# A change to a kernel

A Trainium2 kernel in raw Bass. Each change is traced through the code before it is run; then its result is given, and at the end why.

## The inputs

From the reference program:

~~~python
kernel_name = 'mk_perceiver_d2_seqx_r8_4fb63a'
~~~

The reference program's inputs, by name, type and shape:

~~~text
x: float32 [4, 128, 128]
ctx_1024: float32 [4, 2048, 128]
mask_BxS2_bk1: bool [4, 2048]
L0_xattn_Wq: float32 [128, 128]
L0_xattn_bq: float32 [128]
L0_xattn_Wk: float32 [128, 128]
L0_xattn_bk: float32 [128]
L0_xattn_Wv: float32 [128, 128]
L0_xattn_bv: float32 [128]
L0_xattn_Wo: float32 [128, 128]
L0_xattn_bo: float32 [128]
L0_attn_ln_w: float32 [128]
L0_attn_ln_b: float32 [128]
L0_attn_qkv_w: float32 [384, 128]
L0_attn_qkv_b: float32 [384]
L0_attn_out_w: float32 [128, 128]
L0_attn_out_b: float32 [128]
L0_ffn_wqkv: float32 [2, 128, 1536]
L0_ffn_q_scale: float32 [2, 64]
L0_ffn_k_scale: float32 [2, 64]
L0_ffn_wo: float32 [2, 512, 128]
L0_ffn_ln_g: float32 [2, 128]
L0_ffn_ln_b: float32 [2, 128]
L0_ffn_w1: float32 [2, 128, 682]
L0_ffn_b1: float32 [2, 682]
L0_ffn_w2: float32 [2, 341, 128]
L0_ffn_b2: float32 [2, 128]
L1_xattn_Wq: float32 [128, 128]
L1_xattn_bq: float32 [128]
L1_xattn_Wk: float32 [128, 128]
L1_xattn_bk: float32 [128]
L1_xattn_Wv: float32 [128, 128]
L1_xattn_bv: float32 [128]
L1_xattn_Wo: float32 [128, 128]
L1_xattn_bo: float32 [128]
L1_attn_W_spin: float32 [128, 128]
L1_attn_b_spin: float32 [128]
L1_attn_W_global: float32 [128, 128]
L1_attn_W_J: float32 [128, 128]
L1_attn_beta: float32 [1]
L1_ffn_gate_w: float32 [128, 8]
L1_ffn_sh_gate: float32 [128, 256]
L1_ffn_sh_up: float32 [128, 256]
L1_ffn_sh_down: float32 [256, 128]
L1_ffn_rt_gate: float32 [8, 128, 256]
L1_ffn_rt_up: float32 [8, 128, 256]
L1_ffn_rt_down: float32 [8, 256, 128]
~~~

## The kernel

This version passes the check below. Parts that the changes do not touch are left out, as marked.

~~~python
import concourse.bass as bass
from concourse import mybir
from contextlib import ExitStack
F32 = mybir.dt.float32
BF16 = mybir.dt.bfloat16
U8 = mybir.dt.uint8
U32 = mybir.dt.uint32
ALU = mybir.AluOpType
ACT = mybir.ActivationFunctionType
AX = mybir.AxisListType
P = 128
B = 4
D = 128
H = 16
HD = D // H
CTX = 2048
TILES = CTX // P
# ... lines 18 to 21 left out
VW = HD + 1
HALF_ROWS = 64
SPECIAL = 4
PART_K = (0, 0, 1, 1, 2, 0)
PART_Q = (0, 1, 0, 1, 0, 2)
STACK = len(PART_K) * HD
# ... lines 28 to 49 left out
E = 8
# ... lines 51 to 77 left out
MIDDLE_PE = """
    o_turn_sums:01@7 a_turn_qk:00@4 o_turn:01@7 a_turn_qk:01@0 a_scores:01@2 o_out:01@6 a_scores:00@4 a_scores:02@0
# ... lines 80 to 89 left out
    f_turn_qk:12@2 f_scores:13@0 c_turn:00@7 c_query:00@7 f_scores:12@2 c_stack:00@6 c_stack:01@7 c_max:00@4 f_turn_p:13@0
    c_max:01@4 c_max:02@0 f_weigh:13@7 f_turn_p:12@2 f_out:13@6 f_weigh:12@7 c_max:03@4 f_out:12@6 g_shift:11@7 c_max:04@0
    c_stack:02@6 c_max:05@4 c_max:06@0 g_turn:11@7 c_max:07@2 g_last:11@7 g_wide:11@4 c_stack:03@6 c_max:08@2 g_down:11@6
    c_row:00@7
"""
MIDDLE_ACT = """
    a_norm:00 o_sums:01 a_qkT:00 o_rows:01 a_qkT:01 a_exp:01 a_exp:00 a_exp:02 a_exp:03 a_sums:00 a_sums:01 a_outT:00
# ... lines 97 to 102 left out
    c_take:00 f_exp:12 c_take:01 f_oT:13 f_oT:12 c_take:02 g_rows:11 g_gelu2:11 g_gelu:11 c_take:03 c_rows_taken:00
"""
MIDDLE_DVE = """
    a_inv:00 a_unit:00 a_unit:01 o_attend:01 o_add:01 a_stats:01 a_once:01 a_apply:01 a_attend:00 a_attend:01 a_add:00
# ... lines 107 to 113 left out
    f_prob:13 c_taken:00 f_probT:13 f_prob:12 c_taken:01 f_probT:12 f_add:13 c_taken:02 c_taken:03 f_add:12 g_stats:11
    c_taken:04 g_apply:11 c_taken:05 c_taken:06 c_taken:07 g_act2:11 g_act:11 c_taken:08 g_add:11 end:11
# ... lines 116 to 123 left out
BESIDE = {
    "PE": {(2, 9): "o_turn:00", (2, 11): "o_out:00", (3, 3): "a_turn:00", (3, 23): "a_qkv:00", (3, 27): "a_qkv:01",
# ... lines 126 to 128 left out
           (6, 21): "s_pair:00", (6, 24): "s_scores:00", (6, 31): "s_turn_p:00", (7, 2): "s_field:00", (7, 10): "m_turn:00",
           (7, 12): "m_logits:00", (7, 18): "m_turn_xs:00", (7, 20): "e_mask:00"},
    "ACT": {(2, 9): "o_rows:00", (3, 3): "a_rows:00", (3, 24): "a_square:00", (3, 28): "a_square:01",
            (4, 5): "c_rows:01", (4, 11): "c_take:04", (4, 13): "c_take:05", (4, 14): "c_take:06", (4, 17): "c_take:07",
            (6, 9): "p_rows:00", (6, 16): "s_rows:00", (6, 18): "s_spinT:00", (6, 21): "s_pairT:00", (6, 25): "s_exp:00",
            (6, 31): "s_probsT:00", (7, 4): "s_tanh:00", (7, 10): "m_rows:00", (7, 14): "m_tanh:00", (7, 18): "m_xs_rows:00"},
    "DVE": {(2, 11): "o_add:00", (2, 12): "a_stats:00", (3, 0): "a_apply:00", (3, 1): "a_once:00", (3, 23): "a_bias:00",
            (3, 27): "a_bias:01", (3, 28): "a_length:00", (3, 30): "a_length:01",
            (4, 1): "c_stats:01", (4, 3): "c_apply:01", (4, 9): "c_split:01",
            (6, 11): "p_add:00", (6, 12): "s_stats:00", (6, 14): "s_apply:00", (6, 19): "s_tok:00", (6, 20): "s_mean:00",
            (6, 24): "s_max:00", (6, 28): "s_prob:00", (7, 2): "s_sum:00", (7, 6): "m_stats:00", (7, 8): "m_apply:00",
            (7, 12): "m_best:00", (7, 13): "m_route:00", (7, 16): "m_scaled:00", (7, 20): "e_rows:00"},
}
POOL_FIRST, POOL_NEXT, POOL_LAST, POOL_AFTER = "a_rstd:00", "a_res:00 a_values:00 a_values:01", "c_rstd:01", "c_qexp:02 c_qexp:03"
POOL_END = "s_rstd:00 m_rstd:00 s_rstd:01 m_rstd:01"
END_PE = """
    e_up:00@1 e_up:01@2 e_up:02@3 p_turn:01@5 e_down:00@0 p_out:01@6 e_mask:01@4 e_down:01@0 e_up:03@1 e_down:02@0
    e_up:04@2 s_turn:01@7 e_mask:02@4 e_down:03@0 s_spin:01@5 s_token:01@6 s_pair:01@7 e_up:05@3 s_scores:01@5 e_down:04@0
# ... lines 147 to 158 stand in the diff
    e_silu:06 s_probsT:01 e_silu:07 e_silu:08 s_tanh:01 e_silu:09 e_silu:010 e_silu:011 m_rows:01 e_silu:012 m_tanh:01
    m_xs_rows:01 e_silu:013 e_silu:014 e_silu:015 e_silu:016 e_silu:017 e_silu:10 e_silu:11 e_silu:12 e_silu:13 e_silu:14
    e_silu:15 e_silu:16 e_silu:17 e_silu:18 e_silu:19 e_silu:110 e_silu:111 e_silu:112 e_silu:113 e_silu:114 e_silu:115
    e_silu:116 e_silu:117
"""
END_DVE = """
# ... lines 165 to 171 stand in the diff
RELEASED_BY = {"a_turn": "a_rows", "a_qkv": "a_bias", "a_turn_qk": "a_qkT", "a_scores": "a_exp", "a_weigh": "a_sums",
               "a_turn_sums": "a_attend", "a_turn_out": "a_outT", "a_out": "a_add", "f_turn": "f_hT", "f_qk": "f_rot",
               "f_val": "f_values", "f_turn_qk": "f_qkT", "f_scores": "f_exp", "f_turn_p": "f_probT", "f_weigh": "f_oT",
               "f_out": "f_add", "g_shift": "g_stats", "g_turn": "g_rows", "g_wide": "g_act", "g_last": "g_act2",
               "g_down": "g_add", "o_weigh": "o_sums", "o_turn_sums": "o_attend", "o_turn": "o_rows", "o_out": "o_add",
               "p_turn": "p_rows", "p_out": "p_add", "s_turn": "s_rows", "s_spin": "s_spinT", "s_token": "s_tok",
               "s_pair": "s_pairT", "s_scores": "s_exp", "s_turn_p": "s_probsT", "s_field": "s_sum", "m_turn": "m_rows",
               "m_logits": "m_best", "m_turn_xs": "m_xs_rows", "e_mask": "e_rows", "e_up": "e_act",
# ... lines 180 to 185 stand in the diff
        kind, rest = word.split(":")
        found.append((kind, int(rest[0]), int(rest.split("@")[0][1:])))
    return found
MIDDLE = {"PE": pieces_of(MIDDLE_PE), "ACT": pieces_of(MIDDLE_ACT), "DVE": pieces_of(MIDDLE_DVE), "POOL": pieces_of(MIDDLE_POOL)}
END = {"PE": pieces_of(END_PE), "ACT": pieces_of(END_ACT), "DVE": pieces_of(END_DVE)}
def beside(engine, n, k):
    return pieces_of(BESIDE[engine].get((n, k), ""))
def in_order(engine):
    if engine == "POOL":
        return pieces_of(f"{POOL_FIRST} {POOL_NEXT} {MIDDLE_POOL} {POOL_LAST} {POOL_AFTER} {POOL_END}")
    first, last = [[p for n in batches for k in range(STEPS) for p in beside(engine, n, k)]
                   for batches in ((B - 2, B - 1), range(B, 2 * B))]
    return first + MIDDLE[engine] + last + END[engine]
def middle_counts():
    counts = {}
    for engine in MIDDLE:
        so_far = {}
        for piece in in_order(engine):
            if piece[0] in CROSS_KINDS:
# ... lines 205 to 208 left out
    counts["o_sums", 0, 1] = ("sums_ready", B)
    counts["o_turn_sums", 0, 1] = ("sumsT_psum", B)
    counts["o_attend", 0, 1] = ("attended", B)
    for m in range(MAXES_FIRST[1]):
        counts["c_max", 0, m] = ("x_psum", STEPS * B + m + 1)
        counts["c_taken", 0, m] = ("max_taken", STEPS * B + m + 1)
    counts["c_row", 0, 0] = ("r_psum", 4 * B + 1)
    counts["c_rows_taken", 0, 0] = ("max_rows_ready", 4 * B + 1)
    return counts
def middle_banks(table, owner):
    banks, before = {}, {}
    for word, piece in zip(table.split(), pieces_of(table)):
# ... lines 221 to 223 left out
        before[piece] = [] if piece[0] == "e_down" else sorted({owner[b] for b in own if b in owner})
# ... lines 225 to 230 left out
MID_BANK.update(END_BANK)
MID_BEFORE.update(END_BEFORE)
# ... lines 233 to 241 left out
    banks, before, owner = {}, {}, {}
# ... lines 243 to 245 left out
        before[what] = [owner[b] for b in own if b in owner]
# ... lines 247 to 280 left out
MID_BANK.update({what: BANK_OF[what][0] for what in IN_STEPS})
for m in range(MAXES_FIRST[1]):
    BANK_OF["X", B, m] = [MID_BANK["c_max", 0, m], MID_BANK["c_max", 0, m] + 1]
BANK_OF["R", B, 0] = [MID_BANK["c_row", 0, 0]]
BANK_OF["A", B - 1, 0] = [MID_BANK["o_turn_sums", 0, 1]]
# ... lines 286 to 292 left out
def perceiver(nc, a, out):
    ctx = ExitStack()
    with ctx:
# ... lines 296 to 300 left out
        def sem(name):
            if name not in sems:
                sems[name] = ctx.enter_context(nc.semaphore(name))
            return sems[name]
# ... lines 305 to 315 left out
        vones = sb("vones", [P, 2, TILES, H, VW])
# ... lines 317 to 320 left out
        row_init = q_both[0:SPECIAL, 1, 4:8, :, :].rearrange("d j b q -> d (j b q)")
# ... lines 322 to 326 left out
        neg_part = sb("neg_part", [P, 4, 4])
# ... lines 328 to 358 left out
        hT = sb("hT", [P, B, P])
# ... lines 360 to 365 left out
        xn2 = sb("xn2", [P, B, D])
# ... lines 367 to 375 left out
        value_space = vones[:, 1, :, :, :].rearrange("p t h w -> p (t h w)")
# ... lines 377 to 380 left out
        ps = ctx.enter_context(nc.psum_tensor("ps", [P, 8, BANK], F32))
        OB, XB = 6, 7
        k_twice = nc.dram_tensor("k_twice", (2, H, 2, HD, CTX), BF16, kind="Internal").ap()
        k_once = nc.dram_tensor("k_once", (2, H, 2, HD, CTX), BF16, kind="Internal").ap()
# ... lines 385 to 439 left out
        s_T, s_tok, s_eT, s_probs, s_probsT, s_meanrows, m_xs, m_xsT = [
            space[:, B * P * i:B * P * (i + 1)].rearrange("p (b n) -> p b n", b=B) for space in end_space[0:2] for i in range(4)]
        halves = [end_space[2][:, 2 * P * i:2 * P * (i + 1)] for i in range(8)]
        m_xe, m_silu, m_act = halves[0:2], halves[2:5], halves[5:8]
        s_mean = sb("s_mean", [P, B])
        s_max = sb("s_max", [P, B])
# ... lines 446 to 456 left out
        MU = 2 * E + 2
        def unit_before(g, k, count):
            at = MU * g + k - count
            return (at // MU, at % MU) if at >= 0 else None
        def unit_expert(k):
            return E if k < 2 else (k - 2) // 2
        def unit_weights(k):
            e, half = unit_expert(k), k % 2
            cols = slice(half * P, (half + 1) * P)
            if e < E:
                return gate_up[:, 0, e, cols], gate_up[:, 1, e, cols], down[:, e, half, :]
            return sh_gate_up[:, 0, cols], sh_gate_up[:, 1, cols], sh_down[:, half, :]
        def done(kind, l, i):
            name, count = COUNT_OF[kind, l, i]
            return sem(name), count
# ... lines 472 to 475 left out
        def both(g):
            return slice(2 * g, 2 * g + 2)
        def pe_middle0(pe, keep_clock, free_banks, turn_sums, max_chunk, max_rows):
# ... lines 479 to 489 left out
            def o_turn_sums(l, g):
                free("o_turn_sums", l, g)
# ... lines 492 to 522 left out
            def c_max(l, m):
                free("c_max", l, m)
                max_chunk(B, m, 1)
                max_chunk(B, m, 0)
            def c_row(l, i):
                free("c_row", l, i)
                max_rows(B, i)
            def a_turn(l, g):
                bank = free("a_turn", l, g)
                pe.wait_ge(*done("a_apply", l, g))
                turn(xn2, g, bank).then_inc(signal("a_turn", l, g), 1)
# ... lines 534 to 538 left out
            def a_turn_qk(l, b):
                bank = free("a_turn_qk", l, b)
                pe.wait_ge(*done("a_unit", l, b))
                for i in range(2):
                    for s in range(4):
                        lo = i * D + s * HD
                        last = pe.transpose(ps[0:104, bank + i, s * P:(s + 1) * P], a_qk[:, b, lo:lo + 104], ident[:, :])
                last.then_inc(signal("a_turn_qk", l, b), 1)
            def a_scores(l, u):
# ... lines 548 to 550 left out
                for s in range(4):
                    for i in range(2):
                        rows = slice(32 * (2 * half + i), 32 * (2 * half + i) + HD)
# ... lines 554 to 590 left out
            def f_qk_(l, b):
# ... lines 592 to 594 left out
                for i in range(2):
                    last = pe.matmul(ps[:, bank + i, :], hT[:, b, :], wqkvf[l][:, i * INNER:(i + 1) * INNER], start=True, stop=True)
                last.then_inc(signal("f_qk", l, b), 1)
            def f_val(l, b):
# ... lines 599 to 601 left out
                pe.matmul(ps[:, bank, :], hT[:, b, :], wqkvf[l][:, 2 * INNER:3 * INNER], start=True, stop=True)\
# ... lines 603 to 609 left out
            def f_scores(l, b):
# ... lines 611 to 614 left out
                for c in range(2):
                    pe.matmul(ps[:, bank + c, :].rearrange("p (a k) -> p a k", a=4), ident_bf[:, :], mask,
                              start=True, stop=False, skip_group_check=True)
                for i in range(4):
                    for c in range(2):
                        rows = slice(FD * c, FD * c + FD)
                        last = pe.matmul(ps[:, bank + c, i * P:(i + 1) * P], f_qkT[b][rows, i, :], f_qkT[b][rows, 4 + i, :],
                                         start=False, stop=(i == 3), skip_group_check=True)
# ... lines 623 to 677 left out
            work = {"a_turn": a_turn, "a_qkv": a_qkv_, "a_turn_qk": a_turn_qk, "a_scores": a_scores, "a_weigh": a_weigh,
# ... lines 679 to 681 left out
                    "o_turn_sums": o_turn_sums, "o_turn": o_turn, "o_out": o_out, "c_turn": c_turn, "c_query": c_query,
                    "c_stack": c_stack, "c_max": c_max, "c_row": c_row}
# ... lines 684 to 694 left out
            def s_turn(l, g):
                bank = free("s_turn", l, g)
                pe.wait_ge(*done("s_apply", l, g))
# ... lines 698 to 724 left out
            def s_field(l, g):
                bank = free("s_field", l, g)
                pe.wait_ge(*done("s_probsT", l, g))
                pe.wait_ge(*done("s_tok", l, g))
                pe.wait_ge(*done("s_mean", l, g))
                for b in pair(g):
                    field = ps[:, bank, b % 2 * P:(b % 2 + 1) * P]
                    pe.matmul(field, s_probsT[:, b, :], s_tok[:, b, :], start=True, stop=False)
# ... lines 733 to 744 left out
            def m_turn_xs(l, g):
                bank = free("m_turn_xs", l, g)
                pe.wait_ge(*done("m_scaled", l, g))
                turn(m_xs, g, bank).then_inc(signal("m_turn_xs", l, g), 1)
            def e_mask(g, e):
                bank = free("e_mask", g, e)
                pe.wait_ge(*done("m_route", 0, g))
                for b in pair(g):
                    last = pe.matmul(ps[:, bank, b % 2 * P:(b % 2 + 1) * P], spread(m_hot[:, b, e:e + 1], 1, P), ident_bf[:, :],
                                     start=True, stop=True)
                last.then_inc(signal("e_mask", g, e), 1)
            def e_up(g, k):
                bank = free("e_up", g, k)
                e = unit_expert(k)
                pe.wait_ge(*(done("e_rows", g, e) if e < E else done("m_rows", 0, g)))
                gate, up, _ = unit_weights(k)
                src = m_xe[e % 2] if e < E else flat(xnT[:, both(g), :])
                pe.matmul(ps[:, bank, 0:2 * P], gate, src, start=True, stop=True)
                pe.matmul(ps[:, bank, 2 * P:4 * P], up, src, start=True, stop=True).then_inc(signal("e_up", g, k), 1)
# ... lines 764 to 771 stand in the diff
                         "m_turn_xs": m_turn_xs, "e_mask": e_mask, "e_up": e_up, "e_down": e_down})
            def end():
                pe.wait_ge(sem("max_taken"), 2 * STEPS * B)
                pe.wait_ge(sem("e_taken"), 4 * STEPS * B)
                pe.wait_ge(*done("m_xs_rows", 0, 0))
                pe.wait_ge(*done("e_rows", 0, 0))
                pe.wait_ge(sem("w_e"), loads["w_e"])
                for kind, l, i in END["PE"]:
                    work[kind](l, i)
            def between():
                pe.wait_ge(sem("max_taken"), STEPS * B)
                pe.wait_ge(sem("e_taken"), 2 * STEPS * B)
                pe.wait_ge(sem("v_ready"), 4 * (B + 1))
                pe.wait_ge(sem("k_evacuated"), 4 * (B + 1))
                pe.wait_ge(sem("max_rows_ready"), 4 * B)
                pe.wait_ge(*done("a_bias", 0, 1))
                pe.wait_ge(*done("a_rows", 0, 0))
                keep_clock(0, KEEP["middle"])
                for kind, l, i in MIDDLE["PE"]:
                    work[kind](l, i)
                for kind, l, i in MID_LAST:
                    pe.wait_ge(*done(RELEASED_BY[kind], l, i))
            return work, between, end
        def act_middle0(act, copy, take_sums, take_max_rows):
# ... lines 796 to 800 left out
            def o_sums(l, g):
# ... lines 802 to 816 left out
            def c_rows_taken(l, i):
# ... lines 818 to 833 left out
            def a_exp(l, u):
# ... lines 835 to 838 left out
                act.activation(a_probs[b][half].rearrange("p i s q -> p (i s q)"), wide_bank("a_scores", l, u), ACT.Exp,
                               scale=HD ** 0.5).then_inc(signal("a_exp", l, u), 1)
# ... lines 841 to 846 left out
            def f_hT(l, g):
                act.wait_ge(*done("f_turn", l, g))
                rows = two(MID_BANK["f_turn", l, g])
                copy(hT[0:64, both(g), :], rows[0:64])
                copy(hT[64:P, both(g), 1:P], rows[64:P, :, 0:P - 1]).then_inc(signal("f_hT", l, g), 1)
# ... lines 852 to 890 left out
            work = {"a_rows": a_rows, "a_square": a_square, "a_norm": a_norm_, "a_qkT": a_qkT_, "a_exp": a_exp, "a_sums": a_sums_,
                    "a_outT": a_outT, "f_hT": f_hT, "f_square": f_square, "f_values": f_values, "f_norm": f_norm_,
                    "f_qkT": f_qkT_, "f_exp": f_exp, "f_oT": f_oT_, "g_rows": g_rows, "g_gelu": g_gelu, "g_gelu2": g_gelu2,
                    "o_sums": o_sums, "o_rows": o_rows, "c_rows": c_rows, "c_take": c_take, "c_rows_taken": c_rows_taken}
# ... lines 895 to 910 left out
            def s_exp(l, g):
                act.wait_ge(*done("s_max", l, g))
# ... lines 913 to 919 left out
            def s_tanh(l, g):
                act.wait_ge(*done("s_sum", l, g))
                act.activation(xn2[:, both(g), :], ytmp[:, both(g), :], ACT.Tanh, scale=beta[:, :]).then_inc(signal("s_tanh", l, g), 1)
# ... lines 923 to 931 left out
            def e_silu(g, k):
                act.wait_ge(*done("e_up", g, k))
                if unit_before(g, k, 3):
                    act.wait_ge(*done("e_act", *unit_before(g, k, 3)))
                act.activation(m_silu[k % 3], ps[:, MID_BANK["e_up", g, k], 0:2 * P], ACT.Silu).then_inc(signal("e_silu", g, k), 1)
            work.update({"p_rows": p_rows, "s_rows": s_rows, "s_spinT": s_spinT, "s_pairT": s_pairT, "s_exp": s_exp,
                         "s_probsT": s_probsT_, "s_tanh": s_tanh, "m_rows": m_rows, "m_tanh": m_tanh_, "m_xs_rows": m_xs_rows,
                         "e_silu": e_silu})
            def end():
                for kind, l, i in END["ACT"]:
                    work[kind](l, i)
            def between():
                for kind, l, i in MIDDLE["ACT"]:
                    work[kind](l, i)
            return work, between, end
# ... lines 947 to 950 left out
        def dve_middle0(dve, link, attend, take_max):
# ... lines 952 to 962 left out
            def o_attend(l, g):
                attend(B - 1)
            def o_add(l, g):
                dve.wait_ge(*done("o_out", l, g))
                dve.wait_ge(sem("x_biased"), 1)
                dve.tensor_tensor(x[:, both(g), :], xn2[:, both(g), :], two("o_out", l, g), ALU.add).then_inc(signal("o_add", l, g), 1)
            def c_stats(l, g):
                dve.wait_ge(*done("end", 1, g))
                mean_and_var(x, g)
                dve.tensor_scalar(veps[:, both(g)], meanvar[:, both(g), 1], 1e-5, None, ALU.add).then_inc(signal("c_stats", l, g), 1)
# ... lines 973 to 975 left out
            def c_split(l, g):
# ... lines 977 to 981 left out
                dve.tensor_scalar(rests[0], src, bx[1]["q"][:, :], None, ALU.add)
                link(dve.tensor_scalar(parts[0], src, bx[1]["q"][:, :], None, ALU.add))
# ... lines 984 to 986 left out
            def c_taken(l, m):
                take_max(B, m)
            def a_stats(l, g):
                dve.wait_ge(*done("o_add", l, g))
                mean_and_var(x, g)
                dve.tensor_scalar(veps2[:, 1, both(g)], meanvar[:, both(g), 1], 1e-5, None, ALU.add)
                dve.tensor_scalar(veps2[:, 0, both(g)], meanvar[:, both(g), 1], 1 + 1e-5, 1e-10, ALU.mult, ALU.add)\
                   .then_inc(signal("a_stats", l, g), 1)
            def a_apply(l, g):
                dve.wait_ge(*done("a_rstd", l, g))
                normal(xn2, x, rstd2[:, 0, :], g).then_inc(signal("a_apply", l, g), 1)
# ... lines 998 to 1000 left out
            def a_bias(l, b):
                dve.wait_ge(sem("w_later"), loads["w_later"])
                dve.wait_ge(*done("a_qkv", l, b))
                dve.tensor_tensor(a_qkv[b], ps[:, MID_BANK["a_qkv", l, b], 0:3 * D], bqkv0[:, :], ALU.add)\
                   .then_inc(signal("a_bias", l, b), 1)
            def a_length(l, b):
                dve.wait_ge(*done("a_square", l, b))
                dve.tensor_reduce(a_ss[:, b, :], a_sq[b].rearrange("p (h d) -> p h d", d=HD), AX.X, ALU.add)\
# ... lines 1009 to 1012 left out
            def a_unit(l, b):
                dve.wait_ge(*done("a_inv", l, b // 2))
                dve.tensor_tensor(a_qk[:, b, :].rearrange("p (h d) -> p h d", d=HD),
                                  a_qkv[b][:, 0:2 * D].rearrange("p (h d) -> p h d", d=HD),
                                  wide(a_inv[:, b, :], HD), ALU.mult).then_inc(signal("a_unit", l, b), 1)
            def a_attend(l, b):
                dve.wait_ge(*done("a_turn_sums", l, b))
                sumsT = ps[:, MID_BANK["a_turn_sums", l, b], :].rearrange("p (h w) -> p h w", w=32)
                link(dve.reciprocal(a_rden[:, b, :], sumsT[:, :, HD]))
                dve.tensor_tensor(attn_tok[:, b, :].rearrange("p (h d) -> p h d", d=HD), sumsT[:, :, 0:HD],
                                  wide(a_rden[:, b, :], HD), ALU.mult).then_inc(signal("a_attend", l, b), 1)
            def a_add(l, g):
                dve.wait_ge(*done("a_res", l, g))
                dve.wait_ge(*done("a_out", l, g))
                dve.tensor_tensor(x[:, both(g), :], xres[:, both(g), :], two("a_out", l, g), ALU.add).then_inc(signal("a_add", l, g), 1)
            def two(kind, l, g):
                return ps[:, MID_BANK[kind, l, g], 0:2 * D].rearrange("p (b d) -> p b d", b=2)
            def f_stats(l, g):
                dve.wait_ge(*done("a_add", l, g))
                mean_and_var(x, g)
                dve.tensor_scalar(veps[:, both(g)], meanvar[:, both(g), 1], 1e-5, None, ALU.add).then_inc(signal("f_stats", l, g), 1)
# ... lines 1034 to 1036 left out
            def f_length(l, b):
                dve.wait_ge(*done("f_square", l, b))
                dve.tensor_reduce(f_ss[:, b, :], f_sq[:, b, :].rearrange("p (h d) -> p h d", d=FD), AX.X, ALU.add)\
# ... lines 1040 to 1074 left out
            def f_add(l, b):
                dve.wait_ge(*done("f_out", l, b))
                dve.tensor_tensor(y[:, b, :], y[:, b, :], ps[:, MID_BANK["f_out", l, b], 0:D], ALU.add).then_inc(signal("f_add", l, b), 1)
            def g_stats(l, g):
# ... lines 1079 to 1083 left out
                dve.tensor_scalar(veps[:, both(g)], meanvar[:, both(g), 1], 1e-5, None, ALU.add).then_inc(signal("g_stats", l, g), 1)
# ... lines 1085 to 1087 left out
            def activated(l, g, m, bank):
                rows = slice(0, HT[m])
                return dve.scalar_tensor_tensor(f_act[g][m][rows, :], ps[rows, bank, 0:2 * P], b1f[rows, l, 0, m:m + 1],
                                                f_gelu[g][m][rows, :], ALU.add, ALU.mult)
# ... lines 1092 to 1099 left out
            def g_add(l, g):
                dve.wait_ge(*done("g_res", l, g))
                dve.wait_ge(*done("g_down", l, g))
                dve.tensor_tensor(y[:, both(g), :], ytmp[:, both(g), :], two("g_down", l, g), ALU.add).then_inc(signal("g_add", l, g), 1)
            def end(l, g):
                dve.wait_ge(*done("g_add", l, g))
                dve.tensor_tensor(x[:, both(g), :], x[:, both(g), :], y[:, both(g), :], ALU.add).then_inc(signal("end", l, g), 1)
            work = {"a_stats": a_stats, "a_apply": a_apply, "a_once": a_once, "a_bias": a_bias, "a_length": a_length,
# ... lines 1108 to 1111 left out
                    "o_attend": o_attend, "o_add": o_add, "c_stats": c_stats, "c_apply": c_apply, "c_split": c_split,
                    "c_taken": c_taken}
            def p_add(l, g):
                dve.wait_ge(*done("p_out", l, g))
                dve.wait_ge(sem("x_biased"), 2)
                dve.tensor_tensor(x[:, both(g), :], xn2[:, both(g), :], two("p_out", l, g), ALU.add).then_inc(signal("p_add", l, g), 1)
            def s_stats(l, g):
                dve.wait_ge(*done("p_add", l, g))
                mean_and_var(x, g)
                dve.tensor_scalar(veps[:, both(g)], meanvar[:, both(g), 1], 1e-5, None, ALU.add).then_inc(signal("s_stats", l, g), 1)
            def s_apply(l, g):
                dve.wait_ge(*done("s_rstd", l, g))
                normal(xn, x, rstd, g).then_inc(signal("s_apply", l, g), 1)
            def s_tok_(l, g):
# ... lines 1126 to 1128 left out
                dve.tensor_tensor(s_tok[:, both(g), :], two("s_token", l, g), bias, ALU.add).then_inc(signal("s_tok", l, g), 1)
            def s_mean_(l, g):
                dve.wait_ge(*done("s_spinT", l, g))
                link(dve.tensor_reduce(s_mean[:, both(g)], s_T[:, both(g), :], AX.X, ALU.add))
                dve.tensor_scalar(s_meanrows[:, both(g), :], wide(s_mean[:, both(g)], P), 1.0 / P, None, ALU.mult)\
                   .then_inc(signal("s_mean", l, g), 1)
            def s_max_(l, g):
                dve.wait_ge(*done("s_scores", l, g))
                link(dve.tensor_reduce(s_max[:, both(g)], two("s_scores", l, g), AX.X, ALU.max, negate=True))
                dve.tensor_scalar(s_bias[:, both(g)], s_max[:, both(g)], D ** -0.5, None, ALU.mult).then_inc(signal("s_max", l, g), 1)
# ... lines 1139 to 1143 left out
            def s_sum(l, g):
                dve.wait_ge(*done("s_field", l, g))
                dve.wait_ge(*done("s_tok", l, g))
                dve.tensor_tensor(ytmp[:, both(g), :], two("s_field", l, g), s_tok[:, both(g), :], ALU.add)\
                   .then_inc(signal("s_sum", l, g), 1)
            def m_stats(l, g):
                dve.wait_ge(*done("s_tanh", l, g))
                link(dve.tensor_tensor(x[:, both(g), :], x[:, both(g), :], xn2[:, both(g), :], ALU.add))
                mean_and_var(x, g)
                dve.tensor_scalar(veps[:, both(g)], meanvar[:, both(g), 1], 1e-5, None, ALU.add).then_inc(signal("m_stats", l, g), 1)
# ... lines 1154 to 1161 left out
            def m_route(l, g):
# ... lines 1163 to 1166 left out
                dve.tensor_tensor(m_hot[:, both(g), :], m_rank[:, both(g), :], wide(m_first[:, both(g)], E), ALU.is_equal)\
                   .then_inc(signal("m_route", l, g), 1)
            def m_scaled(l, g):
                dve.wait_ge(*done("m_tanh", l, g))
                link(dve.tensor_scalar(m_score[:, both(g)], m_tanh[:, both(g)], 0.5, 0.5, ALU.mult, ALU.add))
                dve.tensor_tensor(m_xs[:, both(g), :], xn[:, both(g), :], wide(m_score[:, both(g)], D), ALU.mult)\
                   .then_inc(signal("m_scaled", l, g), 1)
            def e_rows(g, e):
                dve.wait_ge(*done("e_mask", g, e))
                dve.wait_ge(*done("m_xs_rows", 0, g))
                if E * g + e >= 2:
                    before = E * g + e - 2
                    dve.wait_ge(*done("e_up", before // E, 3 + 2 * (before % E)))
                dve.tensor_tensor(m_xe[e % 2], flat(m_xsT[:, both(g), :]), ps[:, MID_BANK["e_mask", g, e], 0:2 * P], ALU.mult)\
                   .then_inc(signal("e_rows", g, e), 1)
            def e_act(g, k):
                dve.wait_ge(*done("e_silu", g, k))
                if unit_before(g, k, 3):
# ... lines 1185 to 1199 stand in the diff
                for kind, l, i in MIDDLE["DVE"]:
                    work[kind](l, i)
            return work, between, last
        def pool_middle0(pool, alone):
            def a_rstd(l, g):
                pool.wait_ge(*done("a_stats", l, g))
                pool.tensor_tensor(rstd2[:, :, both(g)], veps2[:, :, both(g)], spread(half_neg[:, both(g)].rearrange("p (a b) -> p a b", a=1), 1, 2),
                                   ALU.pow).then_inc(signal("a_rstd", l, g), 1)
            def a_res(l, g):
                pool.wait_ge(*done("a_once", l, g))
                alone(pool.tensor_tensor(xres[:, both(g), :], x[:, both(g), :], xn[:, both(g), :], ALU.add), "a_half_res", g + 1)
                pool.tensor_tensor(xres[:, both(g), :], xres[:, both(g), :], spread(bout0[:, :].rearrange("p (a n) -> p a n", a=1), 1, 2),
                                   ALU.add).then_inc(signal("a_res", l, g), 1)
            def a_values(l, b):
                pool.wait_ge(*done("a_bias", l, b))
                pool.tensor_copy(a_v[:, b, :, 0:HD], a_qkv[b][:, 2 * D:3 * D].rearrange("p (h d) -> p h d", d=HD))\
                    .then_inc(signal("a_values", l, b), 1)
            def clip(norms, g):
# ... lines 1218 to 1240 left out
            def s_rstd(l, g):
                rstd_of("s_rstd", "s_stats", l, g)
# ... lines 1243 to 1246 left out
            def f_sum(l, b):
                pool.wait_ge(*done("f_rot", l, b))
                pool.tensor_tensor(f_qk[:, b, :], f_cos[:, b, :], f_sin[:, b, :], ALU.add).then_inc(signal("f_sum", l, b), 1)
# ... lines 1250 to 1266 left out
            def g_res(l, g):
# ... lines 1268 to 1270 left out
                pool.tensor_tensor(ytmp[:, both(g), :], y[:, both(g), :], spread(b2f[:, l:l + 1, :], 1, 2), ALU.add)\
                    .then_inc(signal("g_res", l, g), 1)
            work = {"a_rstd": a_rstd, "a_res": a_res, "a_values": a_values, "a_clip": a_clip, "f_rstd": f_rstd, "f_sum": f_sum,
                    "f_clip": f_clip, "f_scale": f_scale, "f_unit": f_unit, "g_copy": g_copy, "g_rstd": g_rstd, "g_res": g_res,
                    "s_rstd": s_rstd, "m_rstd": m_rstd, "c_rstd": c_rstd, "c_pick": c_pick, "c_qexp": c_qexp}
            def some(table):
                for kind, l, i in pieces_of(table):
                    work[kind](l, i)
            def ready_middle():
# ... lines 1280 to 1282 left out
                alone(pool.memset(a_v[:, :, :, HD], 1.0), "a_ones_ready", 1)
# ... lines 1284 to 1305 left out
        def product_rows(r):
            if r < 4:
                return slice(SPECIAL + 2 * HD * (r // 2) + r % 2, SPECIAL + 2 * HD * (r // 2 + 1), 2)
            return slice(SPECIAL + HD * r, SPECIAL + HD * (r + 1))
        def picks_of(copy, pick, parts):
            channels = ident_bf[:, :].rearrange("p (j e d) -> p j e d", e=2, d=HD)
# ... lines 1312 to 1323 left out
        def _(sp):
            def load(dst, src, name):
                sp.dma_start(dst, src).then_inc(sem(name), 16)
# ... lines 1327 to 1331 left out
            def load_context(n):
                sp.dma_start(ctx_in[:, :, :], a["ctx"][n % B].rearrange("(p t) d -> p t d", p=P))\
                  .then_inc(sem("ctx_in_ready"), 16)
            def store_context(n):
                sp.wait_ge(sem("ctxT_ready"), 4 * (n + 1))
                sp.dma_start(ctx_dram[n], ctxT[:, n % 2, :]).then_inc(sem(f"ctxT_stored{n % 2}"), 16)
            def load_turned(n):
                sp.wait_ge(sem("v_psum"), 4 * (n - 1))
                sp.wait_ge(sem(f"ctxT_stored{n % 2}"), 32)
                sp.dma_start(ctxT[:, n % 2, :], ctx_dram[n % B]).then_inc(sem(f"ctxT_loaded{n % 2}"), 16)
            def store_keys(n):
                if n >= 2:
                    for j in range(QUADS):
                        if n > 2 or j:
                            sp.wait_ge(*keys_loaded(n - 2, j))
                def store(dst, i):
                    sp.wait_ge(sem(f"k_part{i}_ready"), 4 * (n + 1))
                    sp.dma_start(dst, k_part[i][:, :]).then_inc(sem("k_stored"), 16)
# ... lines 1350 to 1353 left out
            def load_keys(n, first=0):
                sp.wait_ge(sem("k_stored"), keys_stored(n))
                for h in range(4 * first, H):
                    j, at = h // 2, HALF_ROWS * (h % 2) + SPECIAL
                    twice = k_twice[n % 2, h:h + 1, :, :, :].rearrange("o i d n -> (i d) o n")
                    sp.dma_start(kstack[at:at + 4 * HD, n % 2, j, :], spread(twice, 1, 2))\
                      .then_inc(sem(f"keys{n % 2}_loaded{h // 4}"), 16)
                    sp.dma_start(kstack[at + 4 * HD:at + 6 * HD, n % 2, j, :], k_once[n % 2, h, :, :, :].rearrange("i d n -> (i d) n"))\
                      .then_inc(sem(f"keys{n % 2}_loaded{h // 4}"), 16)
            def load_mask(b):
                src = spread(m_dram[b:b + 1, :].rearrange("o (a n) -> o a n", a=1), 1, PAIRS)
                for e in range(2):
                    sp.dma_start(kstack[HALF_ROWS * e:HALF_ROWS * e + 1, b % 2, :, :], src)\
                      .then_inc(sem(f"mask_stacked{b % 2}"), 16)
            def special_rows(rows, parity, first, name):
                for e in range(2):
                    dst = kstack[HALF_ROWS * e:HALF_ROWS * e + SPECIAL, parity, first:, :]
                    src = spread(rows.rearrange("d (a n) -> d a n", a=1), 1, dst.shape[1])
                    sp.dma_start(dst, src).then_inc(sem(name), 16)
# ... lines 1373 to 1416 left out
            def gated_weights():
                sp.wait_ge(sem("e_psum"), 2 * STEPS * B)
                local_weights(0)
                sp.wait_ge(sem("probs_used"), STEPS * B)
# ... lines 1421 to 1427 left out
            for q in range(4):
                if q == 2:
                    query_key_weights(0)
                sp.dma_start(ctx_in[:, 4 * q:4 * q + 4, :], first_rows[:, 4 * q:4 * q + 4, :]).then_inc(sem(f"ctx_first{q // 2}"), 16)
            cross_weights(0)
            sp.wait_ge(sem("row_init_ready"), 2)
            special_rows(row_init, 0, 2, "rows_stacked")
            sp.wait_ge(sem("t_psum"), 4)
# ... lines 1436 to 1438 left out
            special_rows(row_init, 1, 0, "rows_later")
            load_keys(0, 1)
            sp.wait_ge(sem("t_psum"), 8)
# ... lines 1442 to 1444 left out
            sp.wait_ge(sem("t_psum"), 12)
# ... lines 1446 to 1450 left out
            sp.wait_ge(sem("mask_ready"), 2)
            sp.dma_start(m_dram.rearrange("b (t p) -> (b t) p", p=P), mask_rows[:, :]).then_inc(sem("mask_stored"), 16)
            for n in range(B):
# ... lines 1454 to 1458 left out
                if n < B - 1:
                    sp.wait_ge(sem("e_psum"), 64 * (n + 1))
                    if n == B - 2:
                        sp.wait_ge(sem("mask_stored"), 16)
# ... lines 1463 to 1466 left out
                if n == B - 2:
                    sp.wait_ge(sem("t_psum"), 4 * B)
                    local_weights(1)
            gated_weights()
            for g in range(2):
                sp.wait_ge(*done("g_add", 1, g))
            sp.wait_ge(sem("mask_stacked0"), 32)
            for e in range(2):
                rows = kstack[HALF_ROWS * e:HALF_ROWS * e + SPECIAL, :, :, :]
                sp.dma_start(rows[:, 1, :, :], rows[:, 0, :, :]).then_inc(sem("rows_later"), 16)
            load_keys(B + 1)
            sp.wait_ge(sem("rows_later"), 64)
            load_mask(1)
            for n in (B, B + 1):
                if n == B:
                    load_turned(n + 3)
                store_keys(n + 2)
                sp.wait_ge(sem("e_psum"), 64 * (n + 1))
                load_mask(n + 2 - B)
                load_keys(n + 2)
            sp.wait_ge(sem("e_psum"), 64 * (2 * B - 1))
            load(gate_up[:, 0, :, :], a["L1_ffn_rt_gate"].rearrange("e k n -> k e n"), "w_e")
            load(gate_up[:, 1, :, :], a["L1_ffn_rt_up"].rearrange("e k n -> k e n"), "w_e")
            load(down[:, :, :, :], a["L1_ffn_rt_down"].rearrange("e (t k) n -> k e t n", k=P), "w_e")
# ... lines 1491 to 1499 stand in the diff
                pe.wait_ge(sem(ready), count)
                for b in range(B):
                    last = pe.transpose(ps[:, bank, b * P:(b + 1) * P], src[:, b, :], ident[:, :])
                last.then_inc(sem(name), 1)
            def keep_clock(bank, times):
                wide_ident = spread(ident_bf[:, :].rearrange("p (a k) -> p a k", a=1), 1, 4)
                for _ in range(times):
                    pe.matmul(ps[:, bank, :].rearrange("p (a k) -> p a k", a=4), ident_bf[:, :], wide_ident,
                              start=True, stop=True)
            def free_banks(what):
                for earlier in BEFORE[what]:
                    pe.wait_ge(*freed(earlier))
            def turn_context(n, q):
                free_banks(("T", n, q))
                if n == 0:
                    pe.wait_ge(sem(f"ctx_first{q // 2}"), 32)
                elif q == 0:
                    pe.wait_ge(sem("ctx_in_ready"), 16 * n)
# ... lines 1518 to 1592 left out
            def max_rows(n, j):
                free_banks(("R", n, j))
                pe.wait_ge(sem("neg_split_ready"), 4 * n + j + 1)
                for i in range(4):
                    e, p = i % 2, i // 2
                    last = pe.matmul(ps[head_rows(e, SPECIAL), bank_of(("R", n, j)), p * P:(p + 1) * P], upper(neg_part)[:, i, :],
# ... lines 1599 to 1613 left out
            def weigh(n, k, first):
# ... lines 1615 to 1623 left out
                for u in range(2):
                    t = 2 * (k % QSTEPS) + u
                    for i in range(4):
                        e, p = i % 2, i // 2
                        last = pe.matmul(ps[32 * i:32 * i + VW, ACC, j * P:(j + 1) * P], vones[:, n % 2, t, 4 * j + i, :],
# ... lines 1629 to 1720 left out
        def _(act):
# ... lines 1722 to 1762 left out
            def exponentials(n, k, e, n0):
# ... lines 1764 to 1767 left out
                act.activation(probs[:, s % SLOTS, e, :, :], ps[:, bank_of(("E", s, e)), :].rearrange("p (t q) -> p t q", t=4),
                               ACT.Exp, scale=HD ** -0.5).then_inc(sem("e_taken"), 1)
# ... lines 1770 to 1835 left out
        def _(dve):
# ... lines 1837 to 1841 left out
            def norm(src, dst, tag, link=link):
# ... lines 1843 to 1848 left out
                dve.tensor_scalar(veps[:, :], meanvar[:, :, 1], 1e-5, None, ALU.add)\
# ... lines 1850 to 1855 left out
            def take_values(n, q):
# ... lines 1857 to 1859 left out
                dve.tensor_copy(vones[:, n % 2, 4 * q:4 * q + 4, :, 0:HD],
                                ps[:, bank_of(("V", n, q)), :].rearrange("p (t h d) -> p t h d", t=4, h=H))\
                   .then_inc(sem("v_ready"), 1)
            def first_keys_rest(q):
                cols = slice(q * BANK, (q + 1) * BANK)
                dve.wait_ge(sem("k_part0_ready"), q + 1)
                dve.scalar_tensor_tensor(k_rest[:, cols], ps[:, bank_of(("K", 0, q)), :], bx[0]["k"][:, :], k_part[0][:, cols],
                                         ALU.add, ALU.subtract).then_inc(sem("k_rest_ready"), 1)
            def take_first_keys():
                dve.wait_ge(sem("stack_first"), 1)
                dve.tensor_scalar(kstack[:, 0, 0, 0:BANK], ps[:, bank_of(("S", 0, 0)), :], special[:, 1:2], None, ALU.add)\
# ... lines 1871 to 1881 left out
            def split_max(n, j):
# ... lines 1883 to 1886 left out
                link(dve.tensor_reduce(neg_part[:, :, 1].rearrange("p (a e) -> p a e", a=2), chunks, AX.X, ALU.max, negate=True))
                link(dve.tensor_tensor(neg_part[:, :, 2], neg_part[:, :, 1], upper(neg_part)[:, :, 1], ALU.subtract))
                dve.tensor_tensor(neg_part[:, :, 3], neg_part[:, :, 2], upper(neg_part)[:, :, 2], ALU.subtract)\
                   .then_inc(sem("neg_split_ready"), 1)
            def attend(n):
                dve.wait_ge(sem("sumsT_psum"), n + 1)
                sumsT = ps[:, bank_of(("A", n, 0)), :].rearrange("p (h w) -> p h w", w=32)
                link(dve.reciprocal(rden[:, :], sumsT[:, :, HD]))
                dst = attn_tok[:, n % B, :].rearrange("p (h d) -> p h d", d=HD)
                weight = spread(rden[:, :].rearrange("p (h a) -> p h a", a=1), 2, HD)
                dve.tensor_tensor(dst, sumsT[:, :, 0:HD], weight, ALU.mult).then_inc(sem("attended"), 1)
# ... lines 1898 to 1903 left out
                    elif kind == "A":
                        attend(b)
                    elif kind == "M":
                        take_mask()
                for kind, l, i in beside("DVE", n, k):
                    pieces[kind](l, i)
            def queries(l):
                dve.wait_ge(sem("q_psum"), l + 1)
                dve.wait_ge(sem(f"w_q{l}"), loads[f"w_q{l}"])
                link(dve.tensor_scalar(q_rest[0], ps[:, OB, :], bx[l]["q"][:, :], None, ALU.add))
                dve.tensor_copy(q_part[0][:, :], q_rest[0]).then_inc(sem("q_part0_ready"), 1)
                dve.wait_ge(sem("q_part0_ready"), l + 1)
                link(dve.tensor_tensor(q_rest[1], q_rest[0], q_part[0][:, :], ALU.subtract))
                dve.tensor_copy(q_part[1][:, :], q_rest[1]).then_inc(sem("q_part1_ready"), 1)
                dve.wait_ge(sem("q_part1_ready"), l + 1)
                dve.tensor_tensor(q_part[2][:, :], q_rest[1], q_part[1][:, :], ALU.subtract)\
                   .then_inc(sem("q_part2_ready"), 1)
            def cross_attention(l):
# ... lines 1922 to 1927 stand in the diff
                    for q in range(1, 4):
                        first_keys_rest(q)
                    take_first_keys()
                    for m in range(MAXES_FIRST[0]):
                        take_max(0, m)
                    dve.wait_ge(sem("mask_loaded"), loads["mask_loaded"])
                    dve.tensor_scalar(mask_bias[:, :], mask_u8[:, :], 1.0, -MASKED, ALU.subtract, ALU.mult)\
                       .then_inc(sem("mask_ready"), 1)
                for n in range(n0, n0 + B):
                    for k in range(STEPS):
                        step(n, k)
                if l == 0:
                    return
                attend(n0 + B - 1)
# ... lines 1942 to 1953 stand in the diff
            between()
            dve.memset(vones[:, 1, :, :, HD], 1.0)
            cross_attention(1)
            last()
        @block.gpsimd
        def _(pool):
            def alone(ins, name, count):
                ins.then_inc(sem(name), 1)
                pool.wait_ge(sem(name), count)
            def rstd_of(tag):
                pool.wait_ge(sem("norm_var"), nth("norm_var", tag))
                alone(pool.tensor_tensor(rstd[:, :], veps[:, :], half_neg[:, :], ALU.pow),
                      "norm_rstd", nth("norm_rstd", tag))
            def split_keys(n):
                if n >= 1:
                    pool.wait_ge(sem("k_stored"), keys_stored(n - 1))
                for q in range(4):
                    cols = slice(q * BANK, (q + 1) * BANK)
# ... lines 1972 to 1982 left out
            def bias_residual(l):
                pool.wait_ge(sem(f"w_o{l}"), loads[f"w_o{l}"])
                alone(pool.tensor_tensor(xn2[:, :, :], x[:, :, :],
                                         spread(bx[l]["o"][:, :].rearrange("p (a n) -> p a n", a=1), 1, B), ALU.add),
# ... lines 1987 to 2034 left out
def _constants(np):
# ... lines 2036 to 2043 left out
    both = lambda u, v: np.concatenate([u, v], axis=1)
# ... lines 2045 to 2047 left out
    return {
# ... lines 2049 to 2051 left out
        "c_headmask": (tok[:, None] // HD == np.arange(H)[None, :]).astype(np.float32),
# ... lines 2053 to 2055 left out
def kernel(**inputs):
# ... lines 2057 to 2070 left out
    host.update(_constants(np))
# ... lines 2072 to 2079 left out
~~~

## The check

Each version is built for the chip and then run in the instruction-level simulator with its race detector on. The run must end, and the outputs must be finite and agree with the reference within bounds. A version can fail by a data race, a semaphore race, a deadlock, NaN or inf, wrong values, a read of memory that it has not written, or a refusal by the build. The simulator fills memory that was never written with NaN and refuses most reads of bytes that still belong to an earlier tile. The race detector takes semaphore waits and drains, with what follows from them, as order. Queue order serves between TensorE's matmuls and transposes, except in the row-tile case below; on another engine it does not order a compute instruction's write after an earlier compute instruction's read, whatever the distance. It also counts as data races, when nothing orders them, two engines on one PSUM bank and 32-partition quadrant, reads included; two matmuls from different row tiles of one tiling mode into one bank and quadrant; and two Pool instructions in which different Q7 cores both read or both write the same 16 partitions, the cores being counted from each operand's start partition. A wait on an engine's compute instruction covers its earlier compute instructions. Most reads of SBUF or PSUM bytes last written under another tensor's name are refused, padding included.

## Change 1, to the kernel above

~~~diff
--- before.py
+++ after.py
@@ -147,12 +147,12 @@
     e_up:06@1 e_mask:03@4 e_down:05@0 e_up:07@2 e_up:08@3 s_turn_p:01@7 e_mask:04@4 s_field:01@6 e_down:06@0 e_down:07@0
     e_up:09@1 e_down:08@0 e_up:010@2 e_mask:05@4 e_up:011@3 e_down:09@0 m_turn:01@5 e_up:012@1 m_logits:01@7 e_down:010@0
     e_mask:06@4 e_down:011@0 e_up:013@2 e_down:012@0 m_turn_xs:01@6 e_up:014@3 e_mask:07@4 e_up:015@1 e_mask:10@4
-    e_down:013@0 e_down:014@0 e_up:016@2 e_down:015@0 e_up:017@3 e_down:016@0 e_up:10@1 e_down:017@0 e_up:11@2 e_down:10@0
-    e_up:12@3 e_mask:11@4 e_down:11@0 e_up:13@1 e_down:12@0 e_up:14@2 e_mask:12@4 e_down:13@0 e_up:15@3 e_down:14@0
-    e_up:16@1 e_mask:13@4 e_down:15@0 e_up:17@2 e_down:16@0 e_up:18@3 e_mask:14@4 e_down:17@0 e_up:19@1 e_down:18@0
-    e_up:110@2 e_mask:15@4 e_down:19@0 e_up:111@3 e_down:110@0 e_up:112@1 e_mask:16@4 e_down:111@0 e_up:113@2 e_down:112@0
-    e_up:114@3 e_mask:17@4 e_down:113@0 e_up:115@1 e_down:114@0 e_up:116@2 e_down:115@0 e_up:117@3 e_down:116@0
-    e_down:117@0
+    e_down:013@0 e_down:014@0 e_up:016@2 e_down:015@0 e_up:017@3 e_down:016@0 e_up:10@1 e_down:017@0 e_up:11@2 e_down:10@5
+    e_up:12@3 e_mask:11@4 e_down:11@5 e_up:13@1 e_down:12@5 e_up:14@2 e_mask:12@4 e_down:13@5 e_up:15@3 e_down:14@5
+    e_up:16@1 e_mask:13@4 e_down:15@5 e_up:17@2 e_down:16@5 e_up:18@3 e_mask:14@4 e_down:17@5 e_up:19@1 e_down:18@5
+    e_up:110@2 e_mask:15@4 e_down:19@5 e_up:111@3 e_down:110@5 e_up:112@1 e_mask:16@4 e_down:111@5 e_up:113@2 e_down:112@5
+    e_up:114@3 e_mask:17@4 e_down:113@5 e_up:115@1 e_down:114@5 e_up:116@2 e_down:115@5 e_up:117@3 e_down:116@5
+    e_down:117@5
 """
 END_ACT = """
     e_silu:00 e_silu:01 p_rows:01 e_silu:02 e_silu:03 e_silu:04 s_rows:01 s_spinT:01 s_pairT:01 e_silu:05 s_exp:01
@@ -165,7 +165,7 @@
     e_act:00 e_act:01 e_act:02 p_add:01 s_stats:01 e_rows:01 s_apply:01 e_act:03 e_act:04 e_rows:02 s_mean:01 s_tok:01
     s_max:01 e_act:05 e_rows:03 s_prob:01 e_act:06 e_rows:04 e_act:07 e_act:08 s_sum:01 m_stats:01 e_rows:05 e_act:09
     m_apply:01 e_act:010 e_act:011 m_best:01 m_route:01 e_act:012 e_rows:06 m_scaled:01 e_rows:07 e_act:013 e_act:014
-    e_act:015 e_rows:10 e_act:016 e_act:017 e_act:10 e_act:11 e_rows:11 e_act:12 e_act:13 e_rows:12 e_act:14 e_act:15
+    e_act:015 e_rows:10 e_act:016 e_act:017 e_act:10 e_act:11 e_rows:11 e_act:12 e_act:13 e_rows:12 e_out:00 e_act:14 e_act:15
     e_rows:13 e_act:16 e_act:17 e_rows:14 e_act:18 e_act:19 e_rows:15 e_act:110 e_act:111 e_rows:16 e_act:112 e_act:113
     e_rows:17 e_act:114 e_act:115 e_act:116 e_act:117
 """
@@ -180,6 +180,7 @@
                "c_turn": "c_rows", "c_query": "c_split", "c_stack": "c_take", "c_max": "c_taken", "c_row": "c_rows_taken"}
 CROSS_KINDS = ("o_sums", "o_turn_sums", "o_attend", "c_max", "c_taken", "c_row", "c_rows_taken")
 TWO_BANKS = ("c_max", "a_turn_qk", "a_scores", "f_qk", "f_turn_qk", "f_scores", "f_turn_p", "g_wide")
+SUM_BANK = (0, 5)
 def pieces_of(table):
     found = []
     for word in table.split():
@@ -764,8 +765,9 @@
             def e_down(g, k):
                 pe.wait_ge(*done("e_act", g, k))
                 for b in pair(g):
-                    last = pe.matmul(ps[:, 0, b * P:(b + 1) * P], m_act[k % 3][:, b % 2 * P:(b % 2 + 1) * P], unit_weights(k)[2],
-                                     start=(g == 0 and k == 0 and b == 0), stop=(k == MU - 1 and b % 2 == 1), skip_group_check=True)
+                    last = pe.matmul(ps[:, SUM_BANK[g], b % 2 * P:(b % 2 + 1) * P], m_act[k % 3][:, b % 2 * P:(b % 2 + 1) * P],
+                                     unit_weights(k)[2], start=(k == 0 and b == 2 * g), stop=(k == MU - 1 and b % 2 == 1),
+                                     skip_group_check=True)
                 last.then_inc(signal("e_down", g, k), 1)
             work.update({"p_turn": p_turn, "p_out": p_out, "s_turn": s_turn, "s_spin": s_spin, "s_token": s_token, "s_pair": s_pair,
                          "s_scores": s_scores, "s_turn_p": s_turn_p, "s_field": s_field, "m_turn": m_turn, "m_logits": m_logits,
@@ -1185,15 +1187,19 @@
                     dve.wait_ge(*done("e_down", *unit_before(g, k, 3)))
                 dve.tensor_tensor(m_act[k % 3], m_silu[k % 3], ps[:, MID_BANK["e_up", g, k], 2 * P:4 * P], ALU.mult)\
                    .then_inc(signal("e_act", g, k), 1)
-            work.update({"p_add": p_add, "s_stats": s_stats, "s_apply": s_apply, "s_tok": s_tok_, "s_mean": s_mean_, "s_max": s_max_,
+            def e_out(l, g):
+                dve.wait_ge(*done("e_down", g, MU - 1))
+                dve.tensor_tensor(xn2[:, both(g), :], x[:, both(g), :],
+                                  ps[:, SUM_BANK[g], 0:2 * P].rearrange("p (b d) -> p b d", b=2), ALU.add)\
+                   .then_inc(sem("out_ready"), 1)
+            work.update({"p_add": p_add, "e_out": e_out, "s_stats": s_stats, "s_apply": s_apply, "s_tok": s_tok_, "s_mean": s_mean_, "s_max": s_max_,
                          "s_prob": s_prob, "s_sum": s_sum, "m_stats": m_stats, "m_apply": m_apply, "m_best": m_best,
-                         "m_route": m_route, "m_scaled": m_scaled, "e_rows": e_rows, "e_act": e_act})
+                         "m_route": m_route, "m_scaled": m_scaled, "e_rows": e_rows,
+                         "e_act": e_act})
             def last():
                 for kind, l, i in END["DVE"]:
                     work[kind](l, i)
-                dve.wait_ge(*done("e_down", 1, MU - 1))
-                dve.tensor_tensor(xn2[:, :, :], x[:, :, :], ps[:, 0, :].rearrange("p (b d) -> p b d", b=B), ALU.add)\
-                   .then_inc(sem("out_ready"), 1)
+                e_out(0, 1)
             def between():
                 dve.tensor_copy(band_bf[:, :], band[:, :]).then_inc(sem("band_ready"), 1)
                 dve.wait_ge(sem("rotl_ready"), 2)
@@ -1491,9 +1497,10 @@
             load(sh_gate_up[:, 0, :], a["L1_ffn_sh_gate"], "w_e")
             load(sh_gate_up[:, 1, :], a["L1_ffn_sh_up"], "w_e")
             load(sh_down[:, :, :], a["L1_ffn_sh_down"].rearrange("(t k) n -> k t n", k=P), "w_e")
-            sp.wait_ge(sem("out_ready"), 1)
-            sp.dma_start(out.rearrange("b s d -> s b d"), xn2[:, :, :]).then_inc(sem("out_stored"), 16)
-            sp.wait_ge(sem("out_stored"), 16)
+            for g in range(2):
+                sp.wait_ge(sem("out_ready"), g + 1)
+                sp.dma_start(out.rearrange("b s d -> s b d")[:, both(g), :], xn2[:, both(g), :]).then_inc(sem("out_stored"), 16)
+            sp.wait_ge(sem("out_stored"), 32)
         @block.tensor
         def _(pe):
             def transposes(src, bank, ready, count, name):
@@ -1922,6 +1929,9 @@
                 n0 = B * l
                 if l == 0:
                     norm(x, xn, "xattn0").then_inc(sem("norm_ready"), 1)
+                    dve.memset(neg_part[:, :, 0], 1.0)
+                    dve.memset(vones[:, :, :, :, HD], 1.0)
+                    dve.memset(hT[:, :, :], 0.0)
                     dve.wait_ge(sem("w_k0"), loads["w_k0"])
                     first_keys_rest(0)
                     queries(l)
@@ -1942,12 +1952,9 @@
             dve.memset(ps[:, ACC, :], 0.0).then_inc(sem("consts_ready"), 1)
             dve.memset(row_init, 1.0).then_inc(sem("row_init_ready"), 1)
             dve.wait_ge(sem("row_init_ready"), 1)
-            dve.memset(row_init[0:1, :], 0.0).then_inc(sem("row_init_ready"), 1)
-            dve.memset(neg_part[:, :, 0], 1.0)
-            dve.memset(vones[:, :, :, :, HD], 1.0)
-            dve.memset(hT[:, :, :], 0.0)
             dve.wait_ge(sem("w_base"), loads["w_base"])
             dve.tensor_copy(ident_bf[:, :], ident[:, :]).then_inc(sem("consts_ready"), 1)
+            dve.memset(row_init[0:1, :], 0.0).then_inc(sem("row_init_ready"), 1)
             dve.wait_ge(sem("x_loaded"), 16)
             pieces, between, last = dve_middle0(dve, link, attend, take_max)
             cross_attention(0)
~~~

### Trace

**Step 1. Inventory, in diff order.**
- END_PE: all `e_down:1k` words move from `@0` to `@5`.
- END_DVE: `e_out:00` is inserted after `e_rows:12`.
- `SUM_BANK = (0, 5)` is new.
- `e_down`: writes `ps[:, SUM_BANK[g], b % 2 * P:...]`; `start` is now true at k == 0, b == 2g.
- `e_out(l, g)`: DVE adds x and the sum bank into `xn2[:, both(g), :]` and increments `out_ready`. `last()` ends with `e_out(0, 1)` in place of the single whole add.
- SP: two output DMAs, waits on `out_ready` 1 and 2, and `out_stored` 32.
- `cross_attention(0)`: memsets of `neg_part[:, :, 0]`, the ones column of `vones` and `hT` now follow `norm`.
- Start of DVE: those memsets leave, and the memset of `row_init[0:1]` moves behind the `ident_bf` copy.

**Step 2. Accumulation flags.** Take pair(g) as (2g, 2g+1), as `both` and the old columns suggest. For g=0, k=0, b=0 has start=True: it clears bank 0's bits in all four quadrants and writes columns 0:128. b=1 has start=False and finds bits clear in 128:256, so it overwrites. k=1 adds to both. For g=1, k=0, b=2 clears bank 5 and writes 0:128, then b=3 overwrites 128:256. k=17 adds last, with stop on the odd b. A clear bit overwrites and a set bit adds, as the Trainium skill's PSUM page states. Bank 5's clear cannot touch bank 0's sum, because the zero region is one bank. The sums are right.

**Step 3. Is bank 5 free when `e_down:10` writes it?** `middle_banks` gives an `e_down` piece `before[piece] = []`, so `e_down` gets no bank wait; only `pe.wait_ge(*done("e_act", g, k))` stands. Bank 5's earlier END users are p_turn:01, s_spin:01, s_scores:01 and m_turn:01. The last is released by `m_rows:01` on ACT. ACT's list runs `m_rows:01 e_silu:012 ... e_silu:10`, and `e_act:10` waits for `e_silu:10`. A wait on an engine's compute instruction covers its earlier compute instructions, so e_act:10 implies m_rows:01, and likewise p_rows, s_spinT and s_exp. The DVE read of s_scores, `s_max:01`, precedes e_act:10 on DVE. Every reader of bank 5 is ordered before the write.

**Step 4. Does anything use bank 5 after that?** From e_down:10 onward the table has e_up on 1, 2, 3, e_mask on 4 and e_down on 5. No two-bank kind at 4 occurs there. Nothing else lands in bank 5.

**Step 5. Bank 0 read against PE.** `e_out:00` waits for `done("e_down", 0, 17)`. After e_down:017 PE runs e_up:11@2, e_down:10@5 and so on to e_down:117@5, and never bank 0. DVE's read has bank 0 to itself. For g=1, `e_out(0, 1)` waits for e_down(1, 17), the last PE instruction.

**Step 6. Can the new DVE wait deadlock?** PE places e_down:017 after e_up:10 and before e_up:11. It needs e_act:017. DVE's list has e_act:017, e_act:10, e_act:11, e_rows:11, e_act:12, e_act:13, e_rows:12, e_out:00. By then DVE has already passed e_act:11, whose input e_up:11 follows e_down:017 in the PE stream. No cycle can close.

**Step 7. Counts.** `e_out:00` sits in END["DVE"], so `in_order` feeds it to `middle_counts`, while its increment goes to `out_ready`. Could that shift another count? The lines that form the count (205 to 208) are left out. The per-engine `so_far` is a dictionary, and existing signals bear the kinds' own names; read that way, only the kind `e_out` has the extra entry, and nobody calls `done("e_out", ...)`. No printed line shows a shift. The parse gives ("e_out", 0, 0), so g=0, and `work` has the key.

**Step 8. `xn2` and `x` for g=0.** Earlier DVE reads of `xn2[:, both(0), :]` are o_add:00, p_add:00 and m_stats:00. DVE queue order does not serve for a write after a read. m_stats links its add and then signals; m_rstd on Pool follows it, and m_apply:00 evidently consumes that rstd, though its wait lies in unprinted lines. There is also a chain: m_stats:00's read is inside `link(...)`, which waits for that instruction's completion. ACT's s_tanh:00 write was awaited by m_stats:00. s_tanh:01 touches only both(1). The final values of x come from that linked add, so the read by e_out is ordered too. The operands are one PSUM and one SBUF input, fp32, [128, 2, 128] each, which is legal.

**Step 9. Output DMAs.** SP waits for out_ready 1, stores columns both(0), waits for 2, stores both(1). The first transfer can overlap DVE's write of both(1), but the bytes are disjoint. Both increments of `out_ready` come from DVE, and e_out(0, 1) runs only after many intervening waits. `out_stored` is waited for only at 32, the full total of two DMAs, so no partial sum can meet it. `both` is defined in `perceiver`'s scope, visible to SP. Both halves of `out` are covered.

**Step 10. Moved memsets: who read them by way of `consts_ready`?** `neg_part` column 0 is read by PE in `max_rows` after `neg_split_ready`, incremented by DVE in `split_max`, which comes after the memsets. Column HD of `vones` is read by `weigh`. Its waits are left out, but the printed producer of the values beside it is DVE's `take_values`, which increments `v_ready` later than the memset; that wait covers it. `hT` is first read after f_hT in the middle, far downstream of DVE signals. ACT's copies leave column 0 of rows 64:P, which the memset has zeroed. In `cross_attention` the memsets stand inside `if l == 0` and precede `first_keys_rest`, `take_max` and the steps, so nothing finds unwritten memory. The layer-1 refill of `vones[:, 1, ..., HD]` is retained.

**Step 11. `row_init`.** The first memset increments to 1, DVE waits for 1, and the second increments to 2 after the `ident_bf` copy. The wait between the two overlapping writes remains. New question: SP waits for row_init_ready 2, which now requires w_base. SP's next wait after `special_rows` is t_psum 4, with no load between, and `special_rows` itself loads no weights. The transposes behind t_psum would need the identity; the loading line for w_base is among those left out. Since the earlier version passes and no load lies between the two waits, a w_base load on SP stands before both. No hang follows. `ident_bf` is signalled with the same increment as before, so the `consts_ready` total stands.

**Step 12. Weighing.** No fault follows from the printed lines. The riskiest new access is e_down:10 into bank 5 without a bank wait; `e_act:10` waiting for `e_silu:10`, behind `m_rows:01` on ACT, closes it. The residual doubt lies in the omitted count lines and the omitted waits of `weigh`. The forecast is that the version passes.

Verdict before the run: it passes the check (chance of passing: 88 in 100).

### Result

The version deadlocked.

~~~text
DeadlockException: Deadlock detected!
simulate(): machine quiescent with 14 timeline(s) still parked — deadlock:
  Core 0: PE is stuck at I-8612 (Matmult, kernel.py:768): e_DVE (Sem204) is 54 and must be >= 55. Everything found on this core that adds to it has run; DVE I-12206 (TensorTensor, kernel.py:1188) is the last in program order.
  Core 0: SP is stuck at I-541 (DMACopy, kernel.py:1502): out_ready (Sem146) is 1 and must be >= 2. DVE I-12208 (TensorTensor, kernel.py:1192) would add 1, but DVE is stuck at it.
  Core 0: PL is stuck at I-12709 (EventSemaphore, just after kernel.py:1230): barrier_Pool_Activation_PE_DVE_SP_gather (Sem96) is 1 and must be >= 4. PE I-12702 (Drain, just after kernel.py:768) would add 1, but comes 3 instructions after I-8612, where PE is stuck; 2 more instructions would add to it.
  Core 0: DVE is stuck at I-12208 (TensorTensor, kernel.py:1192): e_PE (Sem203) is 87 and must be >= 88. PE I-8613 (Matmult, kernel.py:768) would add 1, but comes 1 instruction after I-8612, where PE is stuck.
  Core 0: ACT is stuck at I-12701 (EventSemaphore, just after kernel.py:938): barrier_Pool_Activation_PE_DVE_SP_release (Sem97) is 0 and must be >= 1. PL I-12710 (EventSemaphore) would add 4, but comes 1 instruction after I-12709, where PL is stuck.
~~~

## Trying a fix

PE is stuck at line 768, the matmul of `e_down`, needing `e_DVE` at 55 while every increment has run and left 54. DVE waits for PE's last matmul, SP for `out_ready` 2. END_DVE holds 36 `e_act`, and 16 `e_rows` with the one in BESIDE; two `end` pieces likely make 54. The added word `e_out:00` enters `middle_counts` through `in_order` and takes a number there, yet `e_out` increments `out_ready`. Every `e_act` behind it is thus awaited one too high, and `e_act:117` has no successor to make up the unit. Step 7 wrongly assumed one counter per kind. A repair must keep `e_out` out of that count. CROSS_KINDS serves kinds such as `o_attend` with their own semaphores; naming `e_out` there leaves `out_ready` and SP's waits alone.

~~~diff
--- before.py
+++ after.py
@@ -179,5 +179,5 @@
                "m_logits": "m_best", "m_turn_xs": "m_xs_rows", "e_mask": "e_rows", "e_up": "e_act",
                "c_turn": "c_rows", "c_query": "c_split", "c_stack": "c_take", "c_max": "c_taken", "c_row": "c_rows_taken"}
-CROSS_KINDS = ("o_sums", "o_turn_sums", "o_attend", "c_max", "c_taken", "c_row", "c_rows_taken")
+CROSS_KINDS = ("o_sums", "o_turn_sums", "o_attend", "c_max", "c_taken", "c_row", "c_rows_taken", "e_out")
 TWO_BANKS = ("c_max", "a_turn_qk", "a_scores", "f_qk", "f_turn_qk", "f_scores", "f_turn_p", "g_wide")
 SUM_BANK = (0, 5)
~~~

With `e_out` skipped, `e_act:117` should be number 54 again and all other DVE counts return to those of the passing version. PE then finishes, `e_out(0, 1)` runs and SP sees `out_ready` 2. Nothing asks for `done("e_out", ...)`. The risk is that the left-out lines after the CROSS_KINDS test do more than skip the piece, or that the unreached second half of the output hides a fault; both look small. Chance of passing: 93 in 100.

The patched version passed the check.

The run confirms that every wait is now met and the outputs agree; it was not run on a chip. That the skip stands in lines 205 to 208 was a guess at left-out lines, which the pass bears out. The patch cures the fault and gives up nothing of the change. "A repair must keep `e_out` out of that count" is too strong: `e_out` could also stay counted and increment `signal("e_out", l, g)`, with SP waiting on those counts. The second call, `e_out(0, 1)` in `last()`, would then need a table entry of its own, since no printed table holds one.

## Why change 1 failed

The rule comes from the code and the message: a piece that is counted has to raise the counter it is counted on. Before the change each kind in the tables whose increment is printed either did so or stood in `CROSS_KINDS`, as `o_attend` does with "attended". The lines that form the counts are left out; that `e_out` shared a counter with `e_act` and `e_rows` follows from the name `e_DVE`, its total of 54, and the pass of the patch. Earlier shifted waits were met by the next DVE piece, so only the last one exposed the missing unit. On a chip (not run) the same wait could never be met, so the kernel would hang. The Trainium skill's page on debugging hangs lists unsatisfiable semaphore waits as a cause.

The trace in hindsight. Step 7 reached the right place and closed it wrongly. It asked whether the new entry could shift another count, then read the signals as bearing "the kinds' own names". Nothing printed supports that naming.

The printed code points the other way. `CROSS_KINDS` holds kinds that use other semaphores, and entries such as `counts["o_attend", 0, 1] = ("attended", B)` are set by hand. With one counter per kind, there would be little purpose in leaving those kinds out of the count. `e_out`, signalling `out_ready`, belongs to the same class, and the patched version puts it there.

Step 6 ruled out a cycle in the piece order, which holds. It did not compare the counts waited for with the increments made, and this deadlock starts from a count that nobody reaches. Step 5 describes the wait of `e_out(0, 1)` rightly, but the piece waited for never completed. Step 12 inherits the error when it says that no fault follows.

To carry over. When a piece is added to an order table from which semaphore counts are derived, check that it increments the counter it is counted on or is listed among the exceptions. Then compare the last expected value with the total of increments.
